# A change to a kernel

A Trainium2 kernel in raw Bass. Each change is traced through the code before it is run; then its result is given, and at the end why.

## The inputs

From the reference program:

~~~python
kernel_name = 'mk_lm_tower_d2_tok_ids512_r4_522131'
~~~

The reference program's inputs, by name, type and shape:

~~~text
x: int32 [64, 256]
L0_tok_weight: float32 [8000, 128]
L0_attn_Wqkv: float32 [384, 128]
L0_attn_temperature: float32 [8, 1, 1]
L0_attn_Wproj: float32 [128, 128]
L0_attn_bproj: float32 [128]
L0_ffn_W_router: float32 [128, 32]
L0_ffn_b_router: float32 [32]
L0_ffn_W_up: float32 [8, 128, 341]
L0_ffn_b_up: float32 [8, 341]
L0_ffn_W_down: float32 [32, 341, 128]
L0_ffn_b_down: float32 [32, 128]
L1_attn_Wq: float32 [128, 1024]
L1_attn_Wk: float32 [128, 1024]
L1_attn_Wv: float32 [128, 1024]
L1_attn_Wo: float32 [1024, 128]
L1_attn_bo: float32 [128]
L1_ffn_gate_w: float32 [128, 8]
L1_ffn_gate_b: float32 [8]
L1_ffn_w1: float32 [8, 128, 256]
L1_ffn_b1: float32 [8, 256]
L1_ffn_w2: float32 [8, 256, 128]
L1_ffn_b2: float32 [8, 128]
~~~

## The kernel

This version passes the check below. Parts that the changes do not touch are left out, as marked.

~~~python
from contextlib import ExitStack
import concourse.bass as bass
from concourse import mybir
F32 = mybir.dt.float32
F16 = mybir.dt.float16
F32R = mybir.dt.float32r
BF16 = mybir.dt.bfloat16
U32 = mybir.dt.uint32
U16 = mybir.dt.uint16
I32 = mybir.dt.int32
ALU = mybir.AluOpType
ACT = mybir.ActivationFunctionType
AX = mybir.AxisListType
P = 128
C = 128
# ... lines 16 to 28 left out
H1 = 8
# ... lines 30 to 32 left out
PORTS = ((0, 14), (14, 22), (22, 27), (27, 30), (30, 31))
ND = PORTS[-1][1]
NKA = 3
NK = len(PORTS)
XR, WR, YR = 11, 8, 4
# ... lines 38 to 45 left out
RING = END0 + WR
# ... lines 47 to 64 left out
    def __init__(self, eng, sem, base=0):
        self.eng, self.sem, self.base, self.n = eng, sem, base, 0
# ... lines 67 to 71 left out
def lm_tower(nc, x, L0_tok_weight, L0_attn_Wqkv, L0_attn_temperature, L0_attn_Wproj, L0_attn_bproj,
# ... lines 73 to 75 left out
    with ExitStack() as ctx:
        def sb(name, shape, dt=F32):
            return ctx.enter_context(nc.sbuf_tensor(name, shape, dt))
        def sem(name):
            return ctx.enter_context(nc.semaphore(name))
        bank = [ctx.enter_context(nc.psum_tensor(f"bank{n}", [P, 512], F32)) for n in range(8)]
# ... lines 82 to 92 left out
        ident = sb("ident", [P, P])
# ... lines 94 to 148 left out
        before = sb("before", [P, P])
# ... lines 150 to 203 left out
        causal = sb("causal", [P, 3 * P])
        wT = sb("wT", [P, 3, C])
        wqk = sb("wqk", [P, H1, C])
        wvo = sb("wvo", [P, H1, C])
# ... lines 208 to 220 stand in the diff
        rinv = sb("rinv", [P, 4, 2])
        pr_flat = pr_place[:].rearrange("p k n -> p (k n)")
        pr = pr_flat[:, 0:15 * P].rearrange("p (k n) -> p k n", k=5)
        prT = pr_flat[:, 15 * P:21 * P].rearrange("p (k n) -> p k n", k=2)
# ... lines 225 to 288 left out
        with ExitStack() as early:
            def sbe(name, shape):
                return early.enter_context(nc.sbuf_tensor(name, shape, F32))
# ... lines 292 to 295 left out
        wqk_part = [sb(f"wqk_part{k}", [P, H1, C], F32R) for k in range(2)]
        wvo_part = [sb(f"wvo_part{k}", [P, H1, C], F32R) for k in range(2)]
        x_part = [sb(f"x_part{k}", [P, 2, 2 * P], F32R) for k in range(2)]
# ... lines 299 to 360 left out
        ac_ready = sem("ac_ready")
        dn_mm = sem("dn_mm")
# ... lines 363 to 370 stand in the diff
        fold_ready = sem("fold_ready")
        h2_in = [sem(f"h2_in{p}") for p in range(2)]
# ... lines 373 to 376 left out
        xT3_ready = sem("xT3_ready")
        part_ready = sem("part_ready")
# ... lines 379 to 384 stand in the diff
        max_ready = sem("max_ready")
        exp_ready = sem("exp_ready")
# ... lines 387 to 389 left out
        prT_mm = sem("prT_mm")
        prT_ready = sem("prT_ready")
        head_mm = sem("head_mm")
        h3_ready = sem("h3_ready")
# ... lines 394 to 400 stand in the diff
        def t_bank(u):
            return bank[6] if u < TWO_T and u % 2 else bank[5]
        def there(u, count=NB * H1):
            return not isinstance(u, int) or 0 <= u < count
        consts4 = sem("consts4")
# ... lines 406 to 409 left out
        xT4_ready = sem("xT4_ready")
        gate_mm = sem("gate_mm")
        lg4_ready = sem("lg4_ready")
# ... lines 413 to 445 left out
        def gated(i):
            return 0 <= i < NG
        STEPS, STEP_AT, STEP_END = place_steps()
        U = NB * H1
# ... lines 450 to 453 left out
        for t, u in SLOT_OF.items():
            early = u - 4 if t < RING + WR else max(u - 4 - min(3, (t - RING - WR + 2) // 2), (PORTS[portion_of(t)][1] + 1) * 2 * H1 + H1 + 1)
# ... lines 456 to 508 left out
        def _(sp):
# ... lines 510 to 550 left out
            sp.wait_ge(consts4, 10 + 3 * NK)
# ... lines 552 to 578 left out
            def make_bundle():
                sp.wait_ge(w_c, 16 * (12 + NK))
# ... lines 581 to 620 left out
            def load_end(t):
                k, q = portion_of(t), t - RING
                j = t - UNIT0[k]
                if q == 0:
                    sp.wait_ge(head_mm, U)
# ... lines 626 to 651 left out
            def store_h(n):
                sp.wait_ge(h3_ready, n + 1)
                sp.dma_start(h3buf_b[bass.ds(n, 1)].rearrange("a p j c -> (a p) j c"), h3[:, n % 2]).then_inc(h3_out[n % 2], 16)
# ... lines 655 to 685 left out
        def _(pool):
            pool.memset(ident[:], 0.0).then_inc(consts, 1)
# ... lines 688 to 741 left out
            pool.iota(whichi[:], pattern=[[1, E1]], base=0, channel_multiplier=0).then_inc(consts4, 1)
            pool.iota(desti[:], pattern=[[1, 2], [2 * P, TG]], base=0, channel_multiplier=2).then_inc(consts4, 1)
            pool.memset(padrow[:, 0:C + 1], 0.0).then_inc(consts4, 1)
            pool.memset(padrow[:, C + 1:XW].bitcast(U32), NOWHERE).then_inc(consts4, 1)
            for k in range(NK):
                pool.iota(row0[:, k], pattern=[[REGS[k], E1]], base=BASES[k], channel_multiplier=0).then_inc(consts4, 1)
                pool.iota(ui[:, k:k + 1], pattern=[[0, 1]], base=BASES[k], channel_multiplier=UT).then_inc(consts4, 1)
            pool.wait_ge(consts4, 4 + 2 * NK)
            pool.tensor_copy(which[:], whichi[:]).then_inc(consts4, 1)
            for k in range(NK):
                pool.tensor_copy(nextrow[:, k], row0[:, k]).then_inc(consts4, 1)
            pool.tensor_copy(row0f[:], row0[:]).then_inc(consts4, 1)
            pool.tensor_copy(dest[:], desti[:]).then_inc(consts4, 1)
            pool.tensor_copy(uf[:], ui[:]).then_inc(consts4, 1)
            pool.tensor_copy(onesb[:], ones[:]).then_inc(consts4, 1)
            pool.tensor_copy(beforeb[:], before[:]).then_inc(consts4, 1)
            pool.memset(causal[:], 0.0).then_inc(consts4, 1)
            pool.tensor_copy(identb[:], ident[:]).then_inc(consts4, 1)
            pool.wait_ge(consts4, 12 + 3 * NK)
            for k in (0, 2):
                pool.affine_select(out=causal[:, k * P:(k + 1) * P], in_=causal[:, k * P:(k + 1) * P], compare_op=ALU.is_ge,
                                   fill=-BIG, base=0, pattern=[[-1, P]], channel_multiplier=1).then_inc(consts4, 1)
# ... lines 764 to 831 left out
            def normalise(u, h):
                pool.wait_ge(rinv_ready, u + 1)
                pool.tensor_scalar(pr[:, u % PRN, 0:P], pr[:, u % PRN, 0:P], rinv[:, h % 4, 0:1], None, ALU.mult)
                pool.tensor_scalar(pr[:, u % PRN, P:3 * P], pr[:, u % PRN, P:3 * P], rinv[:, h % 4, 1:2], None, ALU.mult)\
                    .then_inc(pr_ready_pool, 1)
            def adding(u, later):
                for d in range(2):
                    if u - 2 - d in RESULT_AT and u - d < U:
                        add_rows(RESULT_AT[u - 2 - d], 2 * d + later)
                    if u - 4 - d in RESULT_AT and u - 2 - d < U:
                        add_residual(RESULT_AT[u - 4 - d], 2 * d + later)
            for u in range(NI * 2 * H1):
                n, h = u // H1, u % H1
                i, p = n // 2, n % 2
                if 0 <= u - N_LAG < POOL_NORM:
# ... lines 847 to 854 stand in the diff
                if u - 2 in STEP_AT and STEPS[STEP_AT[u - 2]][2] is not None:
                    give_unit(STEPS[STEP_AT[u - 2]][2])
                adding(u, 1)
            for q in range(YR):
                pool.wait_ge(z_out[q], given(UNIT0[NK], q))
        @block.scalar
        def _(act):
            act.wait_ge(consts, 7)
            act.wait_ge(prep_t, 1)
            act.activation(ids[:], bank[0][:, 0:P], ACT.Copy).then_inc(ids_ready, 1)
            act.wait_ge(prep_t, 5)
            act.activation(wqkvT[:], bank[1][:, 0:3 * C], ACT.Copy).then_inc(prep_c, 1)
            act.activation(wprojT[:], bank[2][:, 0:C], ACT.Copy).then_inc(prep_c, 1)
            act.wait_ge(prep_t, 7)
            act.activation(headc[:], bank[3][:, 0:H0], ACT.Copy).then_inc(prep_c, 1)
            act.activation(mtemp[:], bank[4][:, 0:P], ACT.Copy).then_inc(prep_c, 1)
            def normalise(dst, src, a):
                for j in range(TG):
                    ins = act.activation(dst[:, j, 0:C], src[:, j], ACT.Identity, bias=nm[:, a, j:j + 1], scale=rs[:, a, j:j + 1])
                return ins
            def first_norm(g, w, p):
                if not isinstance(g, int) or g >= 2:
# ... lines 877 to 880 left out
            def second_turned(g, p):
                act.wait_ge(x2T_mm, g + 1)
                act.activation(x2T[:, p], bank[4 * p + 3][:, :], ACT.Copy).then_inc(x2T_ready, 1)
            def router_exp(g, p):
                act.wait_ge(lg_sub, g + 1)
                act.activation(lg[:, p], lg[:, p], ACT.Exp).then_inc(lg_exp, 1)
            def probs_turned(g, p):
                act.wait_ge(pT_mm, g + 1)
                act.activation(kb[:, bass.ds(g * P, P)], bank[4 * p + 3][:, 0:P], ACT.Copy).then_inc(pT_ready, 1)
            def one(v, w):
                i = 2 * v + w
                g0, r0 = 2 * i, 2 * (i - 1)
                for p in range(2):
                    act.wait_ge(xT_mm, g0 + p + 1)
                    act.activation(xT[:, p], bank[4 * p][:, :], ACT.Copy).then_inc(xT_ready, 1)
                for p in range(2):
                    for m in range(2):
# ... lines 898 to 900 left out
                        act.activation(vv[:, p, 2 * m:2 * m + 2, 0:C], b2[:, :, C:2 * C], ACT.Copy).then_inc(kv_ready, 1)
# ... lines 902 to 916 left out
                for p in range(2):
                    act.wait_ge(oT_mm, g0 + p + 1)
                    act.activation(oT[:, p], bank[4 * p + 1][:, :], ACT.Copy).then_inc(oT_ready, 1)
# ... lines 920 to 934 left out
            for k in range(0, 8, 2):
                act.wait_ge(pcT_mm, k + 1)
                act.activation(pc[:, 4 * k:4 * k + 4], bank[k][:, :].rearrange("p (e t) -> p e t", e=4), ACT.Copy).then_inc(pc_ready, 1)
            act.wait_ge(bup_mm, 1)
            act.activation(bupT[:, 0:2], bank[1][:, 0:16].rearrange("p (k u) -> p k u", k=2), ACT.Copy).then_inc(bup_ready, 1)
            act.activation(bupT[0:FCH[2], 2], bank[1][0:FCH[2], 16:24], ACT.Copy).then_inc(bup_ready, 1)
            words = kb[:].bitcast(U16)
            act.wait_ge(pT_ready, NG)
            act.activation(half16[:, HALF:2 * HALF], words[:, 2 * HALF + 1::2], ACT.Copy).then_inc(cnt_act_ready, 1)
            act.wait_ge(cnt_act_ready, 1)
            for b in range(COUNTS - 1):
                act.wait_ge(cand_ready, b + 1)
                act.activation(junk[:, DTOK:], half16[:, DTOK:], ACT.Sign, bias=cand[:, b % 2:b % 2 + 1], scale=-1.0 / unit_of(b),
                               accum_out=cnta[:, 0:1]).then_inc(cnt_act_ready, 1)
                h, part = b // 3, b % 3
                if h < H1 and part == 1:
                    act.wait_ge(wT_mm, h + 1)
                    act.activation(wT[:], bank[2][:, 0:3 * C].rearrange("p (k c) -> p k c", k=3), ACT.Copy).then_inc(wT_ready, 1)
                if 1 <= h <= H1 and part == 0:
                    act.wait_ge(fold_mm, h)
                    act.activation(wqk[:, h - 1], bank[3][:, 0:C], ACT.Copy, scale=float(C) ** -0.5).then_inc(fold_ready, 1)
                    act.activation(wvo[:, h - 1], bank[3][:, C:2 * C], ACT.Copy).then_inc(fold_ready, 1)
                if b == 3 * H1 + 1:
                    act.wait_ge(bup_mm, 2)
                    act.activation(b1T[:].rearrange("p x k -> p k x"), bank[2][:, 0:2 * E1].rearrange("p (k x) -> p k x", k=2), ACT.Copy)
            act.wait_ge(bup_ready, 2)
            act.wait_ge(consts, 17)
            def rows_turned(e):
                act.wait_ge(xeT_mm, e + 1)
                act.activation(xeT[:], bank[0][:, :], ACT.Copy).then_inc(xeT_ready, 1)
            def hidden(v, last):
                if not first(v):
                    act.wait_ge(ac_ready, 12 * v)
                act.activation(bupg[:, 0:2], bupT[:, 0:2, bass.ds(v, 1)].rearrange("p k a -> p (k a)"), ACT.Copy).then_inc(bup_ready, 1)
                act.activation(bupg[0:FCH[2], 2:3], bupT[0:FCH[2], 2, bass.ds(v, 1)], ACT.Copy).then_inc(bup_ready, 1)
                act.wait_ge(bup_ready, 4 + 2 * v)
                for q in range(4):
                    e = 4 * v + q
                    for k in range(3):
                        act.wait_ge(up_mm, 3 * e + k + 1)
                        act.activation(ac[0:FCH[k], k], bank[1 + k][0:FCH[k], :], ACT.Silu, bias=bupg[0:FCH[k], k:k + 1])\
# ... lines 976 to 980 left out
            for v in range(1, NU - 1):
                hidden(v, False)
# ... lines 983 to 1011 stand in the diff
                act.activation(xT4, bank[GBANK][:, :], ACT.Copy).then_inc(xT4_ready, 1)
            def gaps(g):
                act.wait_ge(gap_ready, g + 1)
                act.activation(tw[:, 1], gap[:], ACT.Exp).then_inc(gap_exp, 1)
            def unit_step(c):
                x, up, down = STEPS[c]
                act.wait_ge(xy_mm, c + 1)
                if x is not None:
                    act.activation(xTu[:, x % 2], xy_bank(c)[:, 0:P], ACT.Copy).then_inc(xTu_ready, 1)
                if down is not None:
                    if down >= 2:
                        act.wait_ge(yu_ready, down - 1)
                    act.activation(yw[:, down % 2], xy_bank(c)[:, P:2 * P], ACT.Copy, scale=xu_at(down)[:, C:C + 1])\
                        .then_inc(yw_ready, 1)
                if up is not None:
                    act.wait_ge(upu_mm, up + 1)
                    for k in range(2):
                        ins = act.activation(hTu[:, up % 3, k], up_bank(c)[:, k * P:(k + 1) * P], ACT.Relu,
                                             bias=wu_at(up)[:, F1 + 2 * C + k:F1 + 2 * C + k + 1])
                    ins.then_inc(hTu_ready, 1)
            def dense_hidden(x):
                for k in range(2):
# ... lines 1034 to 1036 left out
                    act.activation(hd_at(x, k), bank[SBANK[k]][:, :], ACT.Relu, bias=b1T[:, x, k:k + 1]).then_inc(ac_ready, 1)
            def dense_gates_turned():
                act.wait_ge(xT4_mm, NG + 1)
                act.activation(gTd, bank[SBANK[0]][0:E1, :], ACT.Copy).then_inc(xT4_ready, 1)
# ... lines 1041 to 1047 left out
            def heads(i):
                for p in range(2):
                    n = 2 * i + p
                    for h in range(H1):
# ... lines 1052 to 1054 left out
                        for t in LOADS.get(u, ()):
                            if t >= RING and (t - RING) % 2:
                                if t - RING < WR:
                                    act.wait_ge(head_mm, U)
# ... lines 1059 to 1062 left out
                        if u == DENSE_END:
                            dense_gates_turned()
                        if (p, h) == (1, 1) and gated(i - 1):
# ... lines 1066 to 1072 stand in the diff
                                .then_inc(vo_ready, 1)
                        if h == 5 and n + 1 < NB:
# ... lines 1075 to 1080 stand in the diff
                heads(i)
        @block.vector
        def _(dve):
# ... lines 1084 to 1096 left out
            def three_parts(row, out, width):
                low = lg[:, 0].rearrange("p j e -> p (j e)")[:, 0:width]
# ... lines 1099 to 1101 left out
                for k in range(3):
                    bias.done(dve.tensor_copy(cut, src))
                    bias.wait()
                    if k == 0:
                        bias.done(dve.tensor_scalar(part, cut, ident[:, 0:1], None, ALU.mult))
# ... lines 1107 to 1109 left out
                    bias.wait()
                    src = low
                bias.done(dve.tensor_copy(out[:].rearrange("p (j c) -> p j c", j=TG), part.unsqueeze(1).to_broadcast([P, TG, width])))
                bias.wait()
            bias = Steps(dve, bias_step)
# ... lines 1115 to 1303 left out
            dve.tensor_scalar(diag[:, 1], ident[0:E0, 0:E0], quota[0:E0, 0:1], None, ALU.mult).then_inc(diag_ready, 1)
# ... lines 1305 to 1332 left out
            def number(e, q, n):
# ... lines 1334 to 1337 left out
                for c in range(TG):
                    row = bank[5 + c // 2][:, (c % 2) * (P + 1):(c % 2) * (P + 1) + P]
                    ins = dve.tensor_scalar(junk[:, c * P:(c + 1) * P], row, slotc[:, c:c + 1], tbase[:, c:c + 1], ALU.is_le, ALU.add,
                                            accum_out=cnt4[:, c:c + 1])
# ... lines 1342 to 1390 left out
            def sum_rest(n):
                dve.wait_ge(h2_ready, 2 * n + 1)
                dve.tensor_tensor(hx[:, n % 4], hx[:, n % 4], hparts[:, n % 2, 2], ALU.subtract).then_inc(h2_ready, 1)
# ... lines 1394 to 1407 left out
            def prep_norm(n, p):
                prep_now["steps"].wait()
                if not first(n):
                    dve.wait_ge(xT3_mm, n)
                for j in range(2):
# ... lines 1413 to 1422 stand in the diff
                    dve.wait_ge(pr_ready_pool, min(u - 3, POOL_NORM))
                dve.reciprocal(rinv[:, h % 4], rsum[:, h % 4]).then_inc(rinv_ready, 1)
            def norm_first(u, h):
                dve.wait_ge(rinv_ready, u + 1)
                dve.tensor_scalar(pr[:, u % PRN, 0:P], pr[:, u % PRN, 0:P], rinv[:, h % 4, 0:1], None, ALU.mult)
# ... lines 1428 to 1440 stand in the diff
                hh = h3[:].rearrange("p q j c -> p (q j) c")
                dve.wait_ge(h3_ready, 2 * g + 2)
# ... lines 1443 to 1453 left out
            def gate_norm(g):
                gate_steps["now"].wait()
                hh = h3[:].rearrange("p q j c -> p (q j) c")
                if g >= 2:
                    dve.wait_ge(spread, 128 * (g - 1))
                for j in range(TG):
                    ins = dve.tensor_scalar(xr4s[g % 2][:, 0, j, 0:C], hh[:, j], mv4[:, j, 0:1], r4[:, 0, j:j + 1], ALU.subtract, ALU.mult)
                ins.then_inc(xn4_ready, 1)
            def gate_logits(g):
                dve.wait_ge(gate_mm, g + 1)
                dve.tensor_tensor(lg4[:], bank[GBANK][:, 0:TG * E1].rearrange("p (j x) -> p j x", j=TG),
                                  gb[:].unsqueeze(1).to_broadcast([P, TG, E1]), ALU.add).then_inc(lg4_ready, 1)
            def gate_top(g):
                n_ = gate_steps["now"]
                dve.wait_ge(lg4_ready, g + 1)
# ... lines 1469 to 1477 left out
                dve.tensor_tensor(gap[:], top[:, :, 1], top[:, :, 0], ALU.subtract).then_inc(gap_ready, 1)
# ... lines 1479 to 1528 left out
            def gate_place(g):
                n_ = gate_steps["now"]
                dve.wait_ge(rank_mm, g + 1)
                n_.done(dve.tensor_tensor(rk[:], bank[VBANK][:, 0:TG * E1].rearrange("p (j x) -> p j x", j=TG),
                                          nextrow[:, portion(g)].unsqueeze(1).to_broadcast([P, TG, E1]), ALU.add))
                n_.wait()
                dve.tensor_tensor(nextrow[:, portion(g)], nextrow[:, portion(g)], bank[VBANK][:, TG * E1:(TG + 1) * E1], ALU.add).then_inc(rank_read, 1)
            def gate_place_rest(g):
# ... lines 1537 to 1541 left out
                n_.done(dve.tensor_reduce(posf[:], posm[:], AX.X, ALU.add))
# ... lines 1543 to 1547 left out
                gate_steps["per"] = n_.n
            for k, (w, part) in enumerate(((wqk, wqk_part), (wvo, wvo_part))):
                dve.wait_ge(part_ready, k + 1)
# ... lines 1551 to 1557 stand in the diff
            prep_stats(0, 0, 0)
            for k in range(ROOT):
                prep_root(k)
            prep_norm(0, 0)
            assert prep_now["steps"].n == PREP
            def finish(n, q, i, p):
                dve.wait_ge(head_mm, H1 * n + H1)
                if not isinstance(n, int) or n >= 2:
                    dve.wait_ge(h3_out[q], 16 * (i - 1 + p))
                dve.tensor_tensor(h3[:, q], bank[OBANK][:, 0:2 * P].rearrange("p (j c) -> p j c", j=2), hx[:, n % 4], ALU.add)\
                    .then_inc(h3_ready, 1)
            TABLE_PARTS = 7
            def table(k, r):
# ... lines 1571 to 1573 left out
                if r == 0:
                    n_.done(dve.tensor_copy(ends[0:1, k], nextrow[0:1, k]))
                    n_.done(dve.tensor_tensor(nun[:], nextrow[:, k], row0f[:, k], ALU.subtract))
                elif r == 1:
                    n_.done(dve.tensor_scalar(nuni[:], nun[:], float(UT - 1), None, ALU.add))
                elif r == 2:
                    n_.done(dve.tensor_scalar(nuni[:], nuni[:], 7, None, ALU.logical_shift_right))
                elif r == 3:
# ... lines 1582 to 1615 left out
            def slots(i):
                for p in range(2):
                    n = 2 * i + p
                    for h in range(H1):
                        u = H1 * n + h
                        if h in (1, 2, 3) and n + 1 < NB:
                            root = [prep_root, 5 * (h - 1), 1, 1]
                        elif p == 0 and h in (6, 7) and gated(i - 1):
# ... lines 1624 to 1626 left out
                        def root_step(root=root):
                            for _ in range(root[2]):
                                root[0](root[1])
                                root[1] += 1
# ... lines 1631 to 1636 stand in the diff
                        if there(u - N_LAG):
# ... lines 1638 to 1643 stand in the diff
                        root_step()
# ... lines 1645 to 1652 stand in the diff
                        if h == 2 and n + 2 < NB:
                            sum_rest(n + 2)
                        if h == 0 and n + 1 < NB:
# ... lines 1656 to 1663 stand in the diff
                            GATE_SLOTS[p, h](i - 1)
                        if (p, h) == (0, 0) and 0 <= i - 2 < ND:
# ... lines 1666 to 1672 left out
                        for k in range(NK):
                            if i == PORTS[k][1] + 1 and p == 0 and h < TABLE_PARTS:
                                table(k, h)
                        if u - LATE in RESULT_AT and u - LATE >= U:
                            results(RESULT_AT[u - LATE])
            split(0, 0)
# ... lines 1679 to 1687 left out
            for c in range(PORTS[NK - 1][0], ND):
                results(c)
        @block.tensor
        def _(pe):
            pe.wait_ge(consts, 7)
            pe.wait_ge(prep_c, 1)
            pe.transpose(bank[0][:, 0:P], idrowf[:], ident[:]).then_inc(prep_t, 1)
            pe.wait_ge(w_in, 16 * 6)
            pe.wait_ge(prep_c, 2)
            for k in range(3):
                pe.transpose(bank[1][:, k * P:(k + 1) * P], wqkv_n[:, k], ident[:]).then_inc(prep_t, 1)
            pe.transpose(bank[2][:, 0:P], wproj_n[:], ident[:]).then_inc(prep_t, 1)
            pe.transpose(bank[3][:, 0:H0], head[:], ident[0:H0, 0:H0]).then_inc(prep_t, 1)
# ... lines 1701 to 1716 left out
            def turn_probs(g, p):
                pe.wait_ge(pa_ready, g + 1)
                pe.transpose(bank[4 * p + 3][:, 0:P], pa[:, g * TG:(g + 1) * TG].rearrange("p j e -> p (j e)"), ident[:]).then_inc(pT_mm, 1)
            def one(v, w):
# ... lines 1721 to 1761 left out
                for p in range(2):
# ... lines 1763 to 1766 left out
                    if first(i) and p == 0:
                        pe.wait_ge(bias_step, BIAS_STEPS)
                        pe.wait_ge(consts4, 11 + 3 * NK)
# ... lines 1770 to 1801 left out
            def count(b):
                pieces = LAST_PIECES if b == COUNTS - 1 else PIECES
                for k, (c0, c1) in enumerate(pieces):
                    pe.wait_ge(cnt_ready, len(PIECES) * b + k + 1)
                    for c in range(c0, c1, P):
                        ins = pe.matmul(bank[0][:, 0:P], lanes16[:], junk[:, c:c + P], start=(c == 0), stop=(c + P == pieces[-1][1]),
                                        skip_group_check=True)
                if b < COUNTS - 1:
                    pe.wait_ge(cnt_act_ready, b + 2)
                    ins = pe.matmul(bank[0][:, 0:1], lanesh[:], cnta[:, 0:1], start=False, stop=True, skip_group_check=True)
# ... lines 1812 to 1815 left out
            for b in range(COUNTS):
# ... lines 1817 to 1819 left out
                elif b < COUNTS - 1:
                    keep_busy(4 if b // 3 >= H1 or b % 3 == 1 else 2)
                h, part = b // 3, b % 3
                if h < H1 and part == 0:
                    if h > 0:
                        pe.wait_ge(wT_ready, h)
                    for k, w in enumerate((wqn, wkn, wvn)):
                        ins = pe.transpose(bank[2][:, k * C:(k + 1) * C], w[:, h * C:(h + 1) * C], ident[:])
                    ins.then_inc(wT_mm, 1)
                if h < H1 and part == 2:
# ... lines 1830 to 1836 stand in the diff
                    for k in range(2):
                        ins = pe.transpose(bank[2][:, k * E1:(k + 1) * E1], b1n[:, k * P:(k + 1) * P], ident[0:E1, 0:E1])
# ... lines 1839 to 1899 left out
            pe.wait_ge(consts4, 14 + 3 * NK)
            PARTS = ((1, 0), (0, 1), (0, 0))
            def turned(n):
                pe.wait_ge(xn3_ready, n + 1)
                if not first(n):
                    pe.wait_ge(vo_ready, 4 * n)
# ... lines 1906 to 1919 stand in the diff
                else:
                    pe.wait_ge(pr_ready, u + 1 - POOL_NORM)
                if u >= 2:
                    pe.wait_ge(prT_ready, u - 1 if u < TWO_T else u)
                for k in range(3):
                    ins = pe.transpose(t_bank(u)[:, k * P:(k + 1) * P], pr[:, u % PRN, k * P:(k + 1) * P], ident[:])
                ins.then_inc(prT_mm, 1)
            def sums(u, h, p, n):
                o = bank[OBANK]
                if h == 0:
# ... lines 1930 to 1933 left out
                    pe.matmul(o[:, 0:2 * P], onesb[:], bproj3[:, 0:2 * C], start=True, stop=False, skip_group_check=True)
                    pe.wait_ge(vo_ready, 4 * n + 4)
                pe.wait_ge(prT_ready, u + 1)
                v0, v1 = (vo[:, p, j, h * C:(h + 1) * C] for j in range(2))
                pe.matmul(o[:, 0:P], prT[:, h % 2, 0:P], v0, start=False, stop=False, skip_group_check=True)
                pe.matmul(o[:, P:2 * P], prT[:, h % 2, P:2 * P], v0, start=False, stop=False, skip_group_check=True)
                pe.matmul(o[:, P:2 * P], prT[:, h % 2, 2 * P:3 * P], v1, start=False, stop=(h == H1 - 1),
                          skip_group_check=True).then_inc(head_mm, 1)
            def unit_step(c):
# ... lines 1943 to 1947 left out
                if x is not None:
# ... lines 1949 to 1952 left out
                    ins = pe.transpose(xy_bank(c)[:, 0:P], xu_at(x)[:, 0:C], ident[:])
# ... lines 1954 to 1967 left out
            def slots(i):
                for p in range(2):
# ... lines 1970 to 1997 stand in the diff
                            if h > 0:
                                pe.wait_ge(vo_ready, 4 * n + h)
                            for m, (a, b) in enumerate(PARTS):
                                ins = pe.matmul(bank[VBANK][:, :], x_part[b][:, p, (h % 2) * P:(h % 2 + 1) * P],
                                                wvo_part[a][:, 4 * (h // 2):4 * (h // 2) + 4], start=(m == 0), stop=(m == 2))
                            ins.then_inc(vo_mm, 1)
                        if there(u - T_LAG):
# ... lines 2005 to 2013 stand in the diff
                            gate_ranks(i - 1)
                        if u == U + H1:
                            pe.wait_ge(prT_ready, U)
                            pe.wait_ge(h3_ready, NB)
# ... lines 2018 to 2027 left out
            def dense_up(x):
                if x == 0:
                    pe.wait_ge(xT4_ready, NG)
                    pe.wait_ge(w_c, 16 * (16 + NK))
                    pe.wait_ge(exp_ready, U)
                else:
                    pe.wait_ge(ac_ready, UPS + 2 * x)
                for k in range(2):
                    pe.matmul(bank[SBANK[k]][:, :], w1d[:, x, k * P:(k + 1) * P], xT4, start=True, stop=True).then_inc(up_mm, 1)
            def dense_down(x):
                pe.wait_ge(ac_ready, UPS + 2 * x + 2)
                if x == 0:
                    pe.wait_ge(rank_read, ND)
                    pe.wait_ge(vo_ready, 4 * NB)
                if x == 1:
                    pe.wait_ge(lg4_ready, NG)
# ... lines 2044 to 2050 left out
            def dense_turn():
                pe.wait_ge(mask_ready, NG)
                pe.wait_ge(ac_ready, UPS + 2 * E1)
                for j in range(TG):
                    ins = pe.transpose(bank[SBANK[0]][0:E1, j * P:(j + 1) * P], gmat[:, j], ident[:])
                ins.then_inc(xT4_mm, 1)
            def dense_biases():
                pe.wait_ge(xT4_ready, NG + 1)
# ... lines 2059 to 2062 left out
            def gate_turn(g):
                pe.wait_ge(xn4_ready, g + 1)
                for j in range(TG):
                    ins = pe.transpose(bank[GBANK][:, j * P:(j + 1) * P], xr4s[g % 2][:, 0, j, 0:C], ident[:])
                ins.then_inc(xT4_mm, 1)
            def gate_products(g):
                pe.wait_ge(xT4_ready, g + 1)
                for j in range(TG):
                    ins = pe.matmul(bank[GBANK][:, j * E1:(j + 1) * E1], xT4[:, j * P:(j + 1) * P], gw[:], start=True, stop=True)
                ins.then_inc(gate_mm, 1)
            def gate_ranks(g):
                pe.wait_ge(mask_ready, g + 1)
                pe.matmul(bank[VBANK][:, 0:TG * E1], beforeb[:], mask[:].rearrange("p j x -> p (j x)"), start=True, stop=True,
                          skip_group_check=True)
                for k in range(TG):
                    o = bank[VBANK][:, (k + 1) * E1:(TG + 1) * E1].rearrange("p (j x) -> p j x", x=E1)
# ... lines 2079 to 2087 stand in the diff
        'L0_ffn_W_router', 'L0_ffn_b_router', 'L0_ffn_W_up', 'L0_ffn_b_up', 'L0_ffn_W_down', 'L0_ffn_b_down',
        'L1_attn_Wq', 'L1_attn_Wk', 'L1_attn_Wv', 'L1_attn_Wo', 'L1_attn_bo', 'L1_ffn_gate_w', 'L1_ffn_gate_b',
        'L1_ffn_w1', 'L1_ffn_b1', 'L1_ffn_w2', 'L1_ffn_b2']
# ... lines 2091 to 2105 left out
~~~

## The check

Each version is built for the chip and then run in the instruction-level simulator with its race detector on. The run must end, and the outputs must be finite and agree with the reference within bounds. A version can fail by a data race, a semaphore race, a deadlock, NaN or inf, wrong values, a read of memory that it has not written, or a refusal by the build. The simulator fills memory that was never written with NaN and refuses most reads of bytes that still belong to an earlier tile.

## Change 1, to the kernel above

~~~diff
--- before.py
+++ after.py
@@ -208,13 +208,12 @@
         bo = sb("bo", [P, C])
         hx = sb("hx", [P, 4, 2, C])
         hparts = rows4[:].rearrange("p k j c -> p (k j c)")[:, 0:2 * NTAB * 2 * C].rearrange("p (q k j c) -> p q k j c", q=2, k=NTAB, j=2)
-        h3 = sb("h3", [P, 2, 2, C])
+        h3 = wqk[:].rearrange("p h c -> p (h c)")[:, 0:4 * C].rearrange("p (q j c) -> p q j c", q=2, j=2)
         st3 = sb("st3", [P, 2, 6])
         mv3 = sb("mv3", [P, 2, 2])
         r3 = sb("r3", [P, 3, 2])
         xn3 = sb("xn3", [P, 2, C])
-        xT3 = sb("xT3", [P, 2, 2 * P])
-        gT = sb("gT", [P, 2, 4 * P])
+        g_part = [sb(f"g_part{k}", [P, 2, 4 * P], F32R) for k in range(2)]
         vo = vo_place[:].rearrange("p (q j) n -> p q j n", q=2)
         nmax = sb("nmax", [P, 4, 2])
         rsum = sb("rsum", [P, 4, 2])
@@ -363,8 +362,6 @@
         ye_ready = sem("ye_ready")
         written = [sem(f"written{b}") for b in range(NTAB)]
         w_c = sem("w_c")
-        masks_begun = sem("masks_begun")
-        mask_set = sem("mask_set")
         wT_mm = sem("wT_mm")
         wT_ready = sem("wT_ready")
         fold_mm = sem("fold_mm")
@@ -379,6 +376,7 @@
         parts_split = sem("parts_split")
         g_mm = sem("g_mm")
         g_ready = sem("g_ready")
+        low_ready = sem("low_ready")
         vo_mm = sem("vo_mm")
         vo_ready = sem("vo_ready")
         s_mm = sem("s_mm")
@@ -394,7 +392,7 @@
         h3_out = [sem(f"h3_out{p}") for p in range(2)]
         NB = NTOK // (2 * P)
         GBANK, VBANK, SBANK, OBANK = 0, 2, (3, 4), 1
-        S_LAG, N_LAG, T_LAG, O_LAG = 1, 2, 4, 5
+        S_LAG, N_LAG, T_LAG, O_LAG = 2, 3, 5, 6
         PRN = 5
         POOL_NORM = (PORTS[0][1] + 2) * 2 * H1
         TWO_T = (PORTS[0][1] + 2) * 2 * H1 - 2 * T_LAG
@@ -847,8 +845,8 @@
                     normalise(u - N_LAG, (h - N_LAG) % H1)
                 adding(u, 0)
                 if gated(i - 2) and i <= ND and 1 <= h <= TG:
-                    if u - 1 <= U:
-                        pool.wait_ge(exp_ready, u - 1)
+                    if u - 2 <= U:
+                        pool.wait_ge(exp_ready, u - 2)
                     scatter(i - 2, p, h - 1)
                 if i == ND + 1 and p == 0:
                     scatter(ND - 1, h // TG, h % TG)
@@ -983,29 +981,21 @@
             hidden(NU - 1, True)
             def turned(n, p):
                 act.wait_ge(xT3_mm, n + 1)
-                act.activation(xT3[:, p], bank[VBANK][:, 0:2 * P], ACT.Copy)
                 act.activation(x_part[0][:, p], bank[VBANK][:, 0:2 * P], ACT.Copy).then_inc(xT3_ready, 1)
             def exps(u, h):
                 act.wait_ge(max_ready, u + 1)
-                if u >= PRN:
-                    act.wait_ge(prT_mm, u - PRN + 1)
-                s2 = bank[SBANK[h % 2]]
-                act.activation(pr[:, u % PRN, 0:P], s2[:, 0:P], ACT.Exp, bias=nmax[:, h % 4, 0:1],
+                act.activation(pr[:, u % PRN, 0:P], pr[:, u % PRN, 0:P], ACT.Exp, bias=nmax[:, h % 4, 0:1], scale=-1.0,
                                accum_out=rsum[:, h % 4, 0:1])
-                act.activation(pr[:, u % PRN, P:3 * P], s2[:, P:3 * P], ACT.Exp, bias=nmax[:, h % 4, 1:2],
+                act.activation(pr[:, u % PRN, P:3 * P], pr[:, u % PRN, P:3 * P], ACT.Exp, bias=nmax[:, h % 4, 1:2], scale=-1.0,
                                accum_out=rsum[:, h % 4, 1:2]).then_inc(exp_ready, 1)
-                if u + 2 < NB * H1:
-                    set_mask(u + 2)
-            def set_mask(u):
+            def probs_copied(u, h):
+                act.wait_ge(prT_mm, u + 1)
                 if u >= 2:
-                    act.wait_ge(exp_ready, u - 1)
-                act.activation(bank[SBANK[u % 2]][:, 0:3 * P], causal[:], ACT.Copy).then_inc(mask_set, 1)
+                    act.wait_ge(head_mm, u - 1)
+                act.activation(prT[:, h % 2], t_bank(u)[:, 0:3 * P], ACT.Copy).then_inc(prT_ready, 1)
             act.wait_ge(fold_ready, 2 * H1)
             act.activation(wqk_part[0][:], wqk[:], ACT.Copy).then_inc(part_ready, 1)
             act.activation(wvo_part[0][:], wvo[:], ACT.Copy).then_inc(part_ready, 1)
-            act.wait_ge(masks_begun, 2)
-            for u in range(2):
-                set_mask(u)
             turned(0, 0)
             def gates_turned(g):
                 act.wait_ge(xT4_mm, g + 1)
@@ -1066,7 +1056,7 @@
                             gates_turned(i - 1)
                         if h % 2 == 0 and n < NB:
                             act.wait_ge(g_mm, 4 * n + h // 2 + 1)
-                            act.activation(gT[:, h // 2 % 2], bank[GBANK][:, :], ACT.Copy).then_inc(g_ready, 1)
+                            act.activation(g_part[0][:, h // 2 % 2], bank[GBANK][:, :], ACT.Copy).then_inc(g_ready, 1)
                         if h < 4 and n < NB:
                             act.wait_ge(vo_mm, 4 * n + h + 1)
                             act.activation(vo[:, p, h % 2, (h // 2) * 512:(h // 2 + 1) * 512], bank[VBANK][:, :], ACT.Copy)\
@@ -1075,6 +1065,8 @@
                             turned(n + 1, 1 - p)
                         if there(u - S_LAG):
                             exps(u - S_LAG, (h - S_LAG) % H1)
+                        if there(u - T_LAG):
+                            probs_copied(u - T_LAG, (h - T_LAG) % H1)
                         if (p, h) == (1, 5) and gated(i - 1):
                             gaps(i - 1)
             for i in range(NI):
@@ -1413,10 +1405,16 @@
                     ins = dve.tensor_scalar(xn3[:, j], hx[:, n % 4, j], mv3[:, j, 0:1], r3[:, 0, j:j + 1], ALU.subtract, ALU.mult)
                 ins.then_inc(xn3_ready, 1)
             def maxima(u, h):
-                dve.wait_ge(s_mm, u + 1)
-                s2 = bank[SBANK[h % 2]]
-                dve.tensor_reduce(nmax[:, h % 4, 0:1], s2[:, 0:P], AX.X, ALU.max, negate=True)
-                dve.tensor_reduce(nmax[:, h % 4, 1:2], s2[:, P:3 * P], AX.X, ALU.max, negate=True).then_inc(max_ready, 1)
+                dve.wait_ge(s_mm, u // 2 + 1)
+                if u >= PRN:
+                    dve.wait_ge(prT_mm, u - PRN + 1)
+                early = bank[SBANK[1]][:, (h % 2) * P:(h % 2 + 1) * P]
+                late = bank[SBANK[0]][:, (h % 2) * 2 * P:(h % 2 + 1) * 2 * P]
+                dve.tensor_tensor_reduce(out=pr[:, u % PRN, 0:P], in0=early, in1=causal[:, 0:P], scale=-1.0, scalar=3e38,
+                                         op0=ALU.add, op1=ALU.min, accum_out=nmax[:, h % 4, 0:1])
+                dve.tensor_tensor_reduce(out=pr[:, u % PRN, P:3 * P], in0=late, in1=causal[:, P:3 * P], scale=-1.0,
+                                         scalar=3e38, op0=ALU.add, op1=ALU.min, accum_out=nmax[:, h % 4, 1:2])\
+                    .then_inc(max_ready, 1)
             def inverses(u, h):
                 dve.wait_ge(exp_ready, u + 1)
                 if u >= 4:
@@ -1428,13 +1426,12 @@
             def norm_rest(u, h):
                 dve.tensor_scalar(pr[:, u % PRN, P:3 * P], pr[:, u % PRN, P:3 * P], rinv[:, h % 4, 1:2], None, ALU.mult)\
                     .then_inc(pr_ready, 1)
-            def turn(u, h):
-                dve.wait_ge(prT_mm, u + 1)
-                if not isinstance(u, int) or u >= 2:
-                    dve.wait_ge(head_mm, u - 1)
-                dve.tensor_copy(prT[:, h % 2], t_bank(u)[:, 0:3 * P]).then_inc(prT_ready, 1)
+            def low(m):
+                dve.wait_ge(g_ready, m + 1)
+                dve.tensor_tensor(g_part[1][:, m % 2], bank[GBANK][:, :], g_part[0][:, m % 2].bitcast(F32), ALU.subtract)\
+                    .then_inc(low_ready, 1)
             gate_steps = {"per": 0}
-            dve.wait_ge(consts4, 10 + 3 * NK)
+            dve.wait_ge(consts4, 14 + 3 * NK)
             dve.wait_ge(w_c, 16 * 9)
             def gate_stats(g):
                 n_ = gate_steps["now"] = Steps(dve, d_step, gate_steps["per"] * g)
@@ -1551,7 +1548,7 @@
                 dve.tensor_tensor(part[1][:], w[:], part[0][:].bitcast(F32), ALU.subtract).then_inc(parts_split, 1)
             def split(n, p):
                 dve.wait_ge(xT3_ready, n + 1)
-                dve.tensor_tensor(x_part[1][:, p], xT3[:, p], x_part[0][:, p].bitcast(F32), ALU.subtract).then_inc(parts_split, 1)
+                dve.tensor_tensor(x_part[1][:, p], bank[VBANK][:, 0:2 * P], x_part[0][:, p].bitcast(F32), ALU.subtract).then_inc(parts_split, 1)
             for n in range(2):
                 sum_first(n)
                 sum_rest(n)
@@ -1631,6 +1628,8 @@
                             root[2], root[3] = root[3], root[2]
                         if (p, h) == (1, 3) and gated(i - 1):
                             gate_logits(i - 1)
+                        if h == 6 and n + 1 < NB:
+                            split(n + 1, 1 - p)
                         if (p, h) == (1, 7) and 0 <= i - 1 < ND:
                             gate_place(i - 1)
                         root_step()
@@ -1638,6 +1637,8 @@
                             inverses(u - N_LAG, (h - N_LAG) % H1)
                         if there(u - S_LAG):
                             maxima(u - S_LAG, (h - S_LAG) % H1)
+                        if h % 2 == 0 and n < NB:
+                            low(4 * n + h // 2)
                         root_step()
                         if there(u - N_LAG) and u - N_LAG >= POOL_NORM:
                             norm_first(u - N_LAG, (h - N_LAG) % H1)
@@ -1645,8 +1646,6 @@
                         if there(u - N_LAG) and u - N_LAG >= POOL_NORM:
                             norm_rest(u - N_LAG, (h - N_LAG) % H1)
                         root_step()
-                        if there(u - T_LAG):
-                            turn(u - T_LAG, (h - T_LAG) % H1)
                         root_step()
                         if h == 1 and n + 2 < NB:
                             sum_first(n + 2)
@@ -1656,8 +1655,6 @@
                             prep_stats(n + 1, 1 - p, i + p)
                         if h == 3 and n + 1 < NB:
                             prep_norm(n + 1, 1 - p)
-                        if h == 6 and n + 1 < NB:
-                            split(n + 1, 1 - p)
                         if h == O_LAG - 1 and there(u - O_LAG):
                             finish(n - 1, 1 - p, i, p)
                         if (p, h) in GATE_SLOTS and gated(i - 1):
@@ -1830,7 +1827,7 @@
                     pe.wait_ge(wT_ready, h + 1)
                     if h > 0:
                         pe.wait_ge(fold_ready, 2 * h)
-                    pe.matmul(bank[3][:, 0:C], wT[:, 0], wT[:, 1], start=True, stop=True)
+                    pe.matmul(bank[3][:, 0:C], wT[:, 1], wT[:, 0], start=True, stop=True)
                     pe.matmul(bank[3][:, C:2 * C], wT[:, 2], won[:, h], start=True, stop=True).then_inc(fold_mm, 1)
                 if b == 3 * H1:
                     pe.wait_ge(wT_ready, H1)
@@ -1906,14 +1903,22 @@
                 for j in range(2):
                     ins = pe.transpose(bank[VBANK][:, j * P:(j + 1) * P], xn3[:, j], ident[:])
                 ins.then_inc(xT3_mm, 1)
-            def scores(u, h, p, n):
-                s2 = bank[SBANK[h % 2]]
-                g = gT[:, h // 2 % 2, (h % 2) * 2 * P:(h % 2 + 1) * 2 * P]
-                pe.wait_ge(g_ready, 4 * n + h // 2 + 1)
-                pe.wait_ge(mask_set, u + 1)
-                pe.matmul(s2[:, 0:P], g[:, 0:P], xT3[:, p, 0:P], start=False, stop=True, skip_group_check=True)
-                pe.matmul(s2[:, P:3 * P], g[:, P:2 * P], xT3[:, p], start=False, stop=True, skip_group_check=True)\
-                    .then_inc(s_mm, 1)
+            def products(n, h, p):
+                for k in range(2):
+                    for m, (a, b) in enumerate(PARTS):
+                        ins = pe.matmul(bank[GBANK][:, k * 2 * P:(k + 1) * 2 * P], wqk_part[a][:, h + k], x_part[b][:, p],
+                                        start=(m == 0), stop=(m == 2))
+                ins.then_inc(g_mm, 1)
+            def scores(m, p):
+                pe.wait_ge(low_ready, m + 1)
+                if m >= 1:
+                    pe.wait_ge(max_ready, 2 * m)
+                for k, (a, b) in enumerate(PARTS):
+                    pe.matmul(bank[SBANK[1]][:, 0:2 * P], x_part[b][:, p, 0:P],
+                              g_part[a][:, m % 2].rearrange("c (k t) -> c k t", k=2)[:, :, 0:P], start=(k == 0), stop=(k == 2))
+                for k, (a, b) in enumerate(PARTS):
+                    ins = pe.matmul(bank[SBANK[0]][:, :], x_part[b][:, p, P:2 * P], g_part[a][:, m % 2], start=(k == 0), stop=(k == 2))
+                ins.then_inc(s_mm, 1)
             def turns(u, h):
                 if u < POOL_NORM:
                     pe.wait_ge(pr_ready_pool, u + 1)
@@ -1970,28 +1975,16 @@
                     n = 2 * i + p
                     for h in range(H1):
                         u = H1 * n + h
-                        if h == 0 and n < NB:
-                            pe.wait_ge(parts_split, n + 3)
                         if (p, h) == (1, 1) and gated(i - 1):
-                            pe.wait_ge(g_ready, min(4 * n + 1, 4 * NB))
+                            pe.wait_ge(low_ready, min(4 * n + 1, 4 * NB))
                             gate_turn(i - 1)
                         if (p, h) == (1, 3) and gated(i - 1):
-                            pe.wait_ge(g_ready, min(4 * n + 2, 4 * NB))
+                            pe.wait_ge(low_ready, min(4 * n + 2, 4 * NB))
                             gate_products(i - 1)
-                        if h % 2 == 0 and n < NB:
-                            if (p, h) == (1, 2) and gated(i - 1):
-                                pe.wait_ge(xT4_ready, i)
-                            if (p, h) == (1, 4) and gated(i - 1):
-                                pe.wait_ge(lg4_ready, i)
-                            for k in range(2):
-                                for m, (a, b) in enumerate(PARTS):
-                                    ins = pe.matmul(bank[GBANK][:, k * 2 * P:(k + 1) * 2 * P], wqk_part[a][:, h + k], x_part[b][:, p],
-                                                    start=(m == 0), stop=(m == 2))
-                            ins.then_inc(g_mm, 1)
                         if h == 5 and n + 1 < NB:
                             turned(n + 1)
-                        if there(u - S_LAG):
-                            scores(u - S_LAG, (h - S_LAG) % H1, p if h >= S_LAG else 1 - p, n if h >= S_LAG else n - 1)
+                        if h % 2 == 0 and there(u - S_LAG):
+                            scores((u - S_LAG) // 2, p if h >= S_LAG else 1 - p)
                         if h < 4 and n < NB:
                             if h == 0 and p == 0 and gated(i - 2):
                                 pe.wait_ge(rank_read, i - 1)
@@ -2005,9 +1998,19 @@
                             turns(u - T_LAG, (h - T_LAG) % H1)
                         if there(u - O_LAG):
                             sums(u - O_LAG, (h - O_LAG) % H1, p if h >= O_LAG else 1 - p, n if h >= O_LAG else n - 1)
+                        if h == 7 and n + 1 < NB:
+                            pe.wait_ge(parts_split, n + 4)
+                            products(n + 1, 0, 1 - p)
+                        elif h % 2 and h < 7 and n < NB:
+                            if (p, h) == (1, 1) and gated(i - 1):
+                                pe.wait_ge(xT4_ready, i)
+                            if (p, h) == (1, 3) and gated(i - 1):
+                                pe.wait_ge(lg4_ready, i)
+                            pe.wait_ge(low_ready, 4 * n + h // 2 + 1)
+                            products(n, h + 1, p)
                         if (p, h) == (1, 6) and gated(i - 1) and i - 1 < ND:
                             if n + 1 < NB:
-                                pe.wait_ge(xT3_ready, n + 2)
+                                pe.wait_ge(parts_split, n + 4)
                             if n >= NB:
                                 pe.wait_ge(vo_ready, 4 * NB)
                                 pe.wait_ge(rank_read, i - 1)
@@ -2079,9 +2082,9 @@
                     ins = pe.matmul(o, onesb[:], mask[:, k].unsqueeze(1).to_broadcast([P, TG - k, E1]), start=False, stop=True,
                                     skip_group_check=True)
                 ins.then_inc(rank_mm, 1)
-            for k in range(2):
-                pe.matmul(bank[SBANK[k]][:, 0:3 * P], ident[:], causal[:], start=True, stop=True).then_inc(masks_begun, 1)
             turned(0)
+            pe.wait_ge(parts_split, 3)
+            products(0, 0, 0)
             for i in range(NI):
                 slots(i)
 _INS = ['x', 'L0_tok_weight', 'L0_attn_Wqkv', 'L0_attn_temperature', 'L0_attn_Wproj', 'L0_attn_bproj',
~~~

### Trace

1. Diff inventory.
- `h3` becomes a view of `wqk`. `xT3` and `gT` go, and `g_part[0..1]` (F32R, [P,2,512]) arrive.
- `masks_begun` and `mask_set` go, and `low_ready` arrives.
- `S_LAG, N_LAG, T_LAG, O_LAG` become 2, 3, 5, 6.
- The Pool scatter wait becomes `exp_ready >= u - 2`.
- ACT: `turned` makes one copy. `exps` works in place on `pr` with scale -1. `set_mask` goes. `probs_copied` writes `prT`. GBANK is copied into `g_part[0]`.
- DVE: `maxima` uses `tensor_tensor_reduce` from banks 3 and 4 with `causal` into `pr` and `nmax`. `turn` goes. `low` reads GBANK and writes `g_part[1]`. `split` reads VBANK and moves to the head of slot h=6. The `consts4` wait becomes 14+3*NK.
- PE: the fold operands swap. `products` moves to odd slots. `scores` runs once per head pair. The gate waits use `low_ready` and `parts_split`. The prologue runs `products(0,0,0)`.

2. `h3` over `wqk`. Readers of `wqk` are ACT's `wqk_part[0]` copy and DVE's subtraction into `part[1]`, which waits on `part_ready`. The first `h3` write is `finish(0)`, later on DVE, behind `head_mm >= 8`. PE reached that count only after `parts_split >= 3`, which follows both reads. The view takes 4*C of 8*C columns. No hazard here.

3. Algebra of the swap. A matmul gives lhsT.T @ rhs, so `wqk` is now Wk·Wqᵀ and g holds key-side products. In `scores`, x_part (queries) is stationary and g moves. Bank 4 columns k*128 hold head k for early queries and keys 0:P. Bank 3 columns k*256 hold late queries against both key blocks. `maxima` slices `(h % 2) * P` in bank 4 and `(h % 2) * 2 * P` in bank 3. They match.

4. Softmax signs. The reduce writes -(s+causal) and its minimum is -max. `exps` computes exp(-(-(s+causal)) - max), the same value as before. Each instruction has one PSUM tensor input; the other is SBUF `causal`. The VectorE limit on PSUM inputs in the Trainium skill (PSUM page) is kept.

5. `causal` readiness. consts4 counts 4+2*NK from the first group, then 1+NK+7 copies and memsets, which is 12+3*NK, then 2 selects: 14+3*NK. DVE waits for exactly that.

6. Are `pr` slots reused safely? `maxima(u)` waits `prT_mm >= u - 4`, so `turns(u-5)` has finished reading. At u=5 that is count 1, unit 0. ACT writes the same slot only after `max_ready`. Good.

7. `scores(m)` waits `low_ready >= m+1` and `max_ready >= 2m`. At m=1 units 0 and 1 have been read from banks 3 and 4. `maxima` waits `s_mm >= u//2+1`: units 0,1 need 1; units 2,3 need 2. The S banks are covered, and ACT no longer touches them in this phase.

8. `g_part[...][m%2]` reuse. `scores(m-2)` is issued in PE slot 2m-2, and `products(m)` in slot 2m-1 (matmuls complete in order). ACT waits `g_mm >= m+1` before overwriting. Closed by that wait.

9. VBANK. `turned(n+1)` in slot 5 is read by ACT (`xT3_ready`), then by DVE `split(n+1)`, which waits `xT3_ready >= n+2`. Next PE writers are the ranks at (1,6), behind `parts_split >= n+4`, or vo at the next h=0, after slot 7's same wait. The count is 2 weights plus n+2 splits = n+4. Covered.

10. GBANK, odd slots 1, 3, 5. The wait is `low_ready >= 4*n + h//2 + 1`. With n=0: slot 1 waits 1 (low(0)) before product 1; slot 3 waits 2; slot 5 waits 3 before product 3. Each previous content has been read by ACT and DVE.

11. GBANK, slot 7. The code is `pe.wait_ge(parts_split, n + 4)` then `products(n + 1, 0, 1 - p)`. The bank still holds product 4n+3, written in slot 5. Its readers are ACT's g copy in slot 6 and DVE's `low(4n+3)` in slot 6. Does `parts_split >= n+4` imply `low(4n+3)`? In DVE slot 6 the order is `split(n+1,...)`, root step, `inverses`, `maxima(8n+4)`, then `low(4n+3)`. The split increment comes before the low, so it does not.

12. Could another PE wait cover it? n=0, slot 6: `scores(2)` waits `low_ready >= 3`, which is low(2). Slot 7: `turns(2)` waits `pr_ready_pool >= 3`, from Pool `normalise(2)`, which rests on `inverses(2)` in DVE slot 5. `sums(1)` waits `prT_ready >= 2`, from `probs_copied(1)` in ACT slot 6. That follows ACT's own g copy, so the ACT read is ordered. It also follows `exps(4)`, which waits `max_ready >= 5`, from `maxima(4)`. On DVE, `low(3)` stands directly after `maxima(4)`, so it is still not implied. The first demand for `low_ready >= 4` is `scores(3)` in slot 8, after the write.

13. Middle trip n=5: slot 47 waits `parts_split >= 9`, and `low(23)` follows that increment. The turns and sums waits reach `maxima(44)` only. The gate at (1,6) adds nothing beyond `parts_split`. The later DVE normalisation path rests on slot-5 work too. The last product trip, n=NB-2, has the same shape; at n=NB-1 slot 7 issues none.

14. Effect. PE starts a 512-column group over bank 0 in all quadrants with nothing ordering it after VectorE's read of the same bank. The Trainium skill's PSUM page demands a semaphore guard by bank and quadrant between TensorE writes and VectorE reads. Typical timing may let `low(3)` finish while ACT does two exps and a copy, but no wait establishes it.

15. Deadlock check. Slot 0: ACT copies product 0, DVE runs `low(0)`, and PE slot 1 proceeds. ACT slot u needs `maxima(u-2)`, whose `s_mm` comes from PE slot u or u-1. DVE slot 6 needs ACT slot 5. `probs_copied(u-5)` needs `sums(u-7)`, from PE slot u-1. `finish` at h=5 needs `sums(8n-1)`, issued in that PE slot. No cycle is seen.

16. Weighing. The layout, signs, counts and other buffers close. One fault remains: `products(n+1, 0, ...)` in slot 7 lacks an ordering after `low(4n+3)`, first met at n=0. It is a missing happens-before edge on every schedule, so the forecast is that the race detector reports a PSUM conflict on bank 0.

Verdict before the run: it fails with a data race (chance of passing: 8 in 100).

### Result

The version failed with a data race.

~~~text
PsumBankConflict: PSUM bank conflict (core 0): PE WRITE(bank0) and the earlier DVE READ(bank0) both use PSUM bank 0, partitions 0-31, and nothing orders them: the earlier instruction is DVE instruction #2279 and engine PE is only synchronized with DVE instructions through #2278.
Prior Instruction I-27227 : DVE TensorTensor wait:S[g_ready]>=4 out=[dt.float32r@g_part1_set+512:[[1024, 128], [1, 512]]] in=[dt.float32@bank0_set:[[512, 128], [1, 512]], dt.float32@g_part0_set+512:[[1024, 128], [1, 512]]] op=AluOpType.subtract  update:S[low_ready]++1
Current Instruction I-43053 :  PE Matmult wait:S[parts_split]>=4 out=[dt.float32@bank0_set:[[512, 128], [1, 256]]] in=[dt.float32r@x_part0_set+256:[[512, 128], [1, 256]], dt.float32r@wqk_part1_set:[[1024, 128], [1, 128]]] start_tensor_calc=True stop_tensor_calc=False tile_size=(128, 128) tile_position=(0, 0) 
~~~

## Trying a fix

Step 11 found this fault. The message's earlier side is DVE `low(3)`, waiting `g_ready` >= 4 and reading bank 0 (#2279); the current side is the first matmul of `products(1, 0, 1)` behind `parts_split` >= 4, with PE synchronized only through #2278. Slot 7 needs `low_ready >= 4 * n + 4`.

~~~diff
--- before.py
+++ after.py
@@ -2001,4 +2001,5 @@
                         if h == 7 and n + 1 < NB:
                             pe.wait_ge(parts_split, n + 4)
+                            pe.wait_ge(low_ready, 4 * n + 4)
                             products(n + 1, 0, 1 - p)
                         elif h % 2 and h < 7 and n < NB:
~~~

`low_ready` reaches 4n+4 only when `low(4n+3)` has read bank 0, and its `g_ready` wait also orders ACT's copy. DVE reaches that call in slot 6, needing PE work only through slot 6, so the wait closes no cycle. The odd slots already carry their waits. The remaining risk is a second fault behind the first, likely in left-out lines whose waits or bank choices rest on the old lags. Chance of passing: 77 in 100.

The patched version passed the check.

The pass bears out the forecast and the closing of this race in the simulator; the patched version was not run on a chip. The patch cures the fault: it adds a real order and keeps the whole change. It gives up the overlap of `products(n + 1, 0, 1 - p)` with `low(4n+3)`, which was the hazard. The other printed `products` calls need no mend. The left-out lines that the forecast called a likely risk caused no failure.

## Why change 1 failed

The deciding rule is the Trainium skill's, from its PSUM page: a TensorE write and a VectorE read of one bank × quadrant need a semaphore between them. Before the change ACT alone read the g products, and `scores` in slot 7 waited `g_ready` for the last of them before slot 0 wrote the bank again.

A chip is exposed too (not run). The PSUM page says that the two accesses at once raise `PSUM_COLLISION` and that the read returns mostly wrong data. An overwrite before the read would also corrupt `g_part[1]`. Either needs DVE to lag.

The trace in hindsight. The verdict before the run was right, by the true cause. Steps 11 and 12 decided it, and both hold: the slot-6 order on DVE, and the proof that the other PE waits reach only `maxima(4)`. One sentence of step 13 does not hold as written: the gate at (1,6) does add a wait beyond `parts_split`, since `gate_ranks` waits `mask_ready, g + 1`. The lines that raise `mask_ready` are not printed, so whether that wait covers `low(23)` at n=5 is not shown; n=0 has no gate, and the reported race does not depend on it. Step 14 speaks of one 512-column group; `products` writes two groups of 256 columns, which leaves the cause as it is. Step 15 omits that `low(3)` also needs ACT's slot-6 copy; this forms no cycle. The patched version's pass settles, in the simulator, the signs and `causal` addition of step 4, the `h3` view of step 2 and the deadlock doubt of step 15. Step 4 took the semantics of `tensor_tensor_reduce` without a printed definition.

To carry over. When a PSUM bank gains a reader on another engine and the next group's write moves to a new slot, check for each reading engine that some wait before that write counts an increment raised by its last read or ordered after it, be it through another engine, since an earlier increment from the same engine does not cover it.
